# A change to a kernel

A Trainium2 kernel in Tile for eight cores. Each change is traced through the code before it is run; then its result is given, and at the end why.

## The inputs

From the reference program:

~~~python
kernel_name = 'mk_xattn_ffn_d1_seqx_r2_e29240'
~~~

The reference program's inputs, by name, type and shape, before any split over the cores:

~~~text
x: bfloat16 [16, 224, 512]
ctx_1024: bfloat16 [16, 750, 512]
L0_xattn_Wq: bfloat16 [512, 512]
L0_xattn_bq: bfloat16 [512]
L0_xattn_Wk: bfloat16 [512, 512]
L0_xattn_bk: bfloat16 [512]
L0_xattn_Wv: bfloat16 [512, 512]
L0_xattn_bv: bfloat16 [512]
L0_xattn_Wo: bfloat16 [512, 512]
L0_xattn_bo: bfloat16 [512]
L0_ffn_w_gate: bfloat16 [1408, 512]
L0_ffn_w_up: bfloat16 [1408, 512]
L0_ffn_w_down: bfloat16 [512, 1408]
~~~

## The kernel

This version passes the check below.

~~~python
import math
from contextlib import ExitStack
from concourse import bass, mybir
from concourse.masks import make_identity
from concourse.kernels.custom_comms.mesh import tile_mesh_allgather_device
BF = mybir.dt.bfloat16
F32 = mybir.dt.float32
I16 = mybir.dt.int16
I32 = mybir.dt.int32
A = mybir.AluOpType
AF = mybir.ActivationFunctionType
AX = mybir.AxisListType
NB, SQ, SK, D = 2, 224, 750, 512
TP = 112
KP = 125
NKT = 6
I = 1408
IH = 704
GROUPS = [list(range(8))]
SLOT = I + 6 * 128
LOOK = 3
SAFE = 2.0 ** 60
def input_shard_spec():
    all8 = ("core_a", "core_b", "hbm")
    quad = ("core_a", "core_b")
    return {
        "x": (all8, None, None),
        "ctx_1024": (all8, None, None),
        "L0_ffn_w_gate": ("hbm", quad),
        "L0_ffn_w_up": ("hbm", quad),
        "L0_ffn_w_down": (quad, "hbm"),
    }
def bcast(ap, n):
    return ap.unsqueeze(2).broadcast_to([ap.shape[0], ap.shape[1], n])
def kernel(tc, ins, outs):
    nc = tc.nc
    out = outs[0]
    PS = bass.MemoryType.PSUM
    with ExitStack() as stack:
        open_pool = lambda **k: stack.enter_context(tc.tile_pool(**k))
        cp = open_pool(name="const", bufs=1)
        wp = open_pool(name="work", bufs=2)
        psS = open_pool(name="pS", bufs=2, space=PS)
        psA = open_pool(name="pA", bufs=1, space=PS)
        psG = open_pool(name="pG", bufs=3, space=PS)
        early = ExitStack()
        ep = early.enter_context(tc.tile_pool(name="early", bufs=1))
        wnat = {}
        ctx = [ep.tile([KP, NKT, D], BF, name=f"ctx{b}") for b in range(NB)]
        xs = [cp.tile([TP, 2, D], BF, name=f"xin{b}") for b in range(NB)]
        cview = [ins["ctx_1024"][b].rearrange("(t p) d -> p t d", p=KP) for b in range(NB)]
        xview = [ins["x"][b].rearrange("(t p) d -> p t d", p=TP) for b in range(NB)]
        def load_w(name, eng, half):
            if name not in wnat:
                wnat[name] = ep.tile([128, 4, D], BF, name=f"nat_{name}")
            o = slice(2 * half, 2 * half + 2)
            src = ins[f"L0_xattn_{name}"][:, :].rearrange("(o p) c -> p o c", p=128)
            eng.dma_start(out=wnat[name][:, o, :], in_=src[:, o, :])
        bias_nat = cp.tile([16, 128], BF, name="bias_nat")
        def load_b(i, n, eng):
            eng.dma_start(out=bias_nat[4 * i:4 * i + 4, :], in_=ins[f"L0_xattn_{n}"].rearrange("(o p) -> o p", p=128))
        nc.scalar.dma_start(out=xs[0][:], in_=xview[0])
        load_b(0, "bq", nc.scalar)
        load_b(1, "bk", nc.scalar)
        nc.sync.dma_start(out=ctx[0][:, 0:2, :], in_=cview[0][:, 0:2, :])
        nc.sync.dma_start(out=ctx[0][:, 2:4, :], in_=cview[0][:, 2:4, :])
        load_w("Wk", nc.scalar, 0)
        nc.sync.dma_start(out=ctx[0][:, 4:6, :], in_=cview[0][:, 4:6, :])
        load_w("Wq", nc.sync, 0)
        load_w("Wv", nc.sync, 0)
        load_w("Wv", nc.sync, 1)
        W = ep.tile([128, I + IH], BF, name="Wffn")
        wg, wu, wd = ins["L0_ffn_w_gate"], ins["L0_ffn_w_up"], ins["L0_ffn_w_down"]
        Wgu = W[:, 0:I].rearrange("p (t c) -> p t c", c=128)
        nc.sync.dma_start(out=Wgu[:, 0:5, :], in_=wg[0:640, :].rearrange("(t p) c -> p t c", p=128))
        nc.sync.dma_start(out=Wgu[0:64, 5, :], in_=wg[640:704, :])
        nc.sync.dma_start(out=Wgu[64:128, 5, :], in_=wu[0:64, :])
        load_w("Wk", nc.sync, 1)
        load_w("Wq", nc.sync, 1)
        nc.sync.dma_start(out=Wgu[:, 6:11, :], in_=wu[64:704, :].rearrange("(t p) c -> p t c", p=128))
        nc.sync.dma_start(out=W[:, I:I + IH], in_=wd[:, :])
        nc.sync.dma_start(out=ctx[1][:], in_=cview[1])
        nc.sync.dma_start(out=xs[1][:], in_=xview[1])
        load_w("Wo", nc.sync, 0)
        load_w("Wo", nc.sync, 1)
        ident = cp.tile([128, 128], BF, name="ident")
        make_identity(nc, ident[:])
        load_b(2, "bv", nc.gpsimd)
        load_b(3, "bo", nc.gpsimd)
        bo_row = cp.tile([1, D], BF, name="bo_row")
        nc.gpsimd.dma_start(out=bo_row[:], in_=ins["L0_xattn_bo"].rearrange("(o p) -> o p", o=1))
        ones = cp.tile([128, 32], BF, name="ones")
        nc.vector.memset(ones[:], 1.0)
        ones_row = cp.tile([1, 128], BF, name="ones_row")
        nc.vector.memset(ones_row[:], 1.0)
        ones_f = cp.tile([128, 1], F32, name="ones_f")
        nc.vector.memset(ones_f[:], 1.0)
        mhalf = cp.tile([128, 2], F32, name="mhalf")
        nc.vector.memset(mhalf[:], -0.5)
        tasks = []
        def T(eng, fn, *deps, acq=(), rel=(), at=0, mode="full", lag=0):
            t = dict(eng=eng, fn=fn, deps=list(deps), acq=acq, rel=rel, at=at, mode=mode, lag=lag, id=len(tasks), users=[])
            for d in t["deps"]:
                d["users"].append(t)
            tasks.append(t)
            return t
        def order(slots):
            for t in reversed(tasks):
                t["rank"] = min(t["eng"].values()) + t["lag"] + max((u["rank"] + 150 for u in t["users"]), default=0)
            free = dict(slots)
            clock = {e: 0.0 for e in ("PE", "ACT", "DVE", "Pool", "SP")}
            mode = "full"
            left, done, out_, rels = list(tasks), {}, [], []
            while left:
                best = None
                for t in left:
                    if any(d["id"] not in done for d in t["deps"]):
                        continue
                    for e, ns in t["eng"].items():
                        ready = t["at"]
                        for d in t["deps"]:
                            end, de = done[d["id"]]
                            ready = max(ready, end + d["lag"] + (180 if de != e else (0 if e == "PE" else 127)))
                        start = max(ready, max(clock.values()) if e == "ALL" else clock[e])
                        if e == "ALL":
                            start = ready
                        avail = dict(free)
                        when = start
                        for r in t["acq"]:
                            if avail[r] > 0:
                                avail[r] -= 1
                                continue
                            nxt = sorted(x for x in rels if x[1] == r)
                            taken = sum(1 for q in t["acq"] if q == r) - free[r]
                            if len(nxt) < max(taken, 1):
                                when = None
                                break
                            when = max(when, nxt[max(taken, 1) - 1][0] + 150)
                        if when is None:
                            continue
                        if e == "PE" and t["mode"] != mode:
                            ns = ns + 109
                        key = (when, -t["rank"], t["id"])
                        fin = when + ns
                        if best is None or (key if best[1] is not t else (fin,)) < (best[0] if best[1] is not t else (best[3],)):
                            best = (key, t, e, fin, when)
                if best is None:
                    raise RuntimeError(f"no task can start: {free} {rels} {[(t['id'], t['acq'], t['eng']) for t in left if all(d['id'] in done for d in t['deps'])]}")
                _, t, e, fin, when = best
                for x in sorted(x for x in rels if x[0] + 150 <= when):
                    free[x[1]] += 1
                    rels.remove(x)
                for r in t["acq"]:
                    if free[r] > 0:
                        free[r] -= 1
                    else:
                        x = min(x for x in rels if x[1] == r)
                        rels.remove(x)
                for r in t["rel"]:
                    rels.append((fin, r))
                if e == "ALL":
                    for k in clock:
                        clock[k] = max(clock[k], when) + t["eng"]["ALL"]
                else:
                    clock[e] = fin
                    if e == "PE":
                        mode = t["mode"]
                done[t["id"]] = (fin, e)
                left.remove(t)
                out_.append((when, t["id"], t, e))
            out_.sort(key=lambda x: x[:2])
            return out_
        ENG = {"DVE": nc.vector, "ACT": nc.scalar, "Pool": nc.gpsimd}
        def evac(e, o, i):
            (nc.vector.tensor_copy if e == "DVE" else nc.scalar.copy)(o, i)
        def biased(e, o, i, bias):
            if e == "ACT":
                nc.scalar.activation(o, i, AF.Identity, bias=bias)
            else:
                nc.vector.tensor_scalar(o, i, bias, None, A.add)
        def act_ns(n):
            return 55 + 0.833 * n
        def ev32(n):
            return {"DVE": 70 + 1.04 * n, "ACT": act_ns(n)}
        def ev16(n):
            return {"DVE": 60 + 0.53 * n, "ACT": act_ns(n)}
        def mm(cols):
            return {"PE": cols / 1.95}
        R = {}
        WT, ctxTt, WTt = {}, {}, {}
        def transpose_w(name, o, at):
            if name not in WT:
                WT[name] = cp.tile([128, 4, D], BF, name=f"T_{name}")
            key = ("w", name, o)
            def pe(e):
                R[key] = ps = psG.tile([128, 4, 2, 128], BF, name="g")
                for o2 in range(2):
                    for c in range(4):
                        nc.tensor.transpose(ps[:, c, o2, :], wnat[name][:, o + o2, c * 128:(c + 1) * 128], ident[:])
            p = T(mm(8 * 128), pe, acq=("G",), at=at)
            q = T(ev16(1024), lambda e: evac(e, WT[name][:, :, o * 128:(o + 2) * 128], R.pop(key)[:].rearrange("p c o k -> p c (o k)")), p, rel=("G",))
            WTt[name, o] = WTt[name, o + 1] = q
        ctxT = cp.tile([128, 4, NB * SK], BF, name="ctxT")
        def transpose_ctx(b, t, at):
            key = ("c", b, t)
            def pe(e):
                R[key] = ps = psG.tile([128, 4, 2, 128], BF, name="g")
                for t2 in range(2):
                    for c in range(4):
                        nc.tensor.transpose(ps[:, c, t2, :KP], ctx[b][:, t + t2, c * 128:(c + 1) * 128], ident[:KP, :KP])
            def ev(e):
                evac(e, ctxT[:, :, b * SK + t * KP: b * SK + (t + 2) * KP].rearrange("p c (t k) -> p c t k", k=KP), R.pop(key)[:, :, :, :KP])
            p = T(mm(8 * 125), pe, acq=("G",), at=at)
            ctxTt[b, t] = T(ev16(1000), ev, p, rel=("G",))
        def layernorm(src, dst, *deps, at=0):
            k = len(tasks)
            st = wp.tile([TP, 6], F32, name=f"ln_st{k}", bufs=1)
            mv = wp.tile([TP, 2], F32, name=f"ln_mv{k}", bufs=1)
            rs = wp.tile([TP, 1], F32, name=f"ln_rs{k}", bufs=1)
            nm = wp.tile([TP, 1], F32, name=f"ln_nm{k}", bufs=1)
            def stats(e):
                nc.vector.bn_aggr(mv[:], st[:])
                nc.vector.tensor_scalar(rs[:], mv[:, 1:2], 1e-5, None, A.add)
            a = T({"DVE": 602}, lambda e: nc.vector.bn_stats(st[:], src()), *deps, at=at)
            b = T({"DVE": 272}, stats, a)
            c = T({"Pool": 505}, lambda e: nc.gpsimd.tensor_tensor(rs[:], rs[:], mhalf[:TP, :1], A.pow), b)
            d = T({"DVE": 71}, lambda e: nc.vector.scalar_tensor_tensor(nm[:], mv[:, 0:1], -1.0, rs[:], A.mult, A.mult), c)
            return T({"ACT": 707}, lambda e: nc.scalar.activation(dst(), src(), AF.Identity, bias=nm[:], scale=rs[:]), d)
        QT = cp.tile([128, 4, NB * SQ], BF, name="QT")
        KT = cp.tile([128, 4, NB * SK], BF, name="KT")
        V = cp.tile([KP, NB * NKT, D], BF, name="V")
        biasT = cp.tile([128, 16], F32, name="biasT")
        xnT, xnTt, Kt, Qt, Vt = {}, {}, {}, {}, {}
        def norm_x(b, at):
            xn = wp.tile([TP, 2, D], BF, name=f"xn{b}", bufs=1)
            xnT[b] = wp.tile([128, 4, 2 * TP], BF, name=f"xnT{b}", bufs=1)
            ln = [layernorm(lambda t=t: xs[b][:, t, :], lambda t=t: xn[:, t, :], at=at) for t in range(2)]
            def pe(e):
                R["x", b] = ps = psG.tile([128, 4, 2, TP], BF, name="g")
                for t in range(2):
                    for c in range(4):
                        nc.tensor.transpose(ps[:, c, t, :], xn[:, t, c * 128:(c + 1) * 128], ident[:TP, :TP])
            p = T(mm(8 * TP), pe, *ln, acq=("G",))
            xnTt[b] = T(ev16(896), lambda e: evac(e, xnT[b][:], R.pop(("x", b))[:].rearrange("p c t k -> p c (t k)")), p, rel=("G",))
        def proj_q(b, o):
            def pe(e):
                R["q", b, o] = pq = psG.tile([128, SQ], F32, name="g")
                for c in range(4):
                    nc.tensor.matmul(pq[:], WT["Wq"][:, c, o * 128:(o + 1) * 128], xnT[b][:, c, :], start=(c == 0), stop=(c == 3))
            p = T(mm(4 * SQ), pe, WTt["Wq", o], xnTt[b], bias_p, acq=("G",))
            Qt[b, o] = T({"DVE": 358, "ACT": act_ns(SQ)}, lambda e: biased(e, QT[:, o, b * SQ:(b + 1) * SQ], R.pop(("q", b, o))[:], biasT[:, o:o + 1]), p, bias_t, rel=("G",))
        def proj_k(b, o):
            Kt[b, o] = []
            for n in range(2):
                s = b * SK + n * 375
                def pe(e, s=s):
                    R["k", o, s] = pk = psG.tile([128, 375], F32, name="g")
                    for c in range(4):
                        nc.tensor.matmul(pk[:], WT["Wk"][:, c, o * 128:(o + 1) * 128], ctxT[:, c, s:s + 375], start=(c == 0), stop=(c == 3))
                p = T(mm(1500), pe, WTt["Wk", o], ctxTt[b, 2 * n], ctxTt[b, 2 * n + 2], bias_p, acq=("G",))
                Kt[b, o].append(T(
                    {"DVE": 516, "ACT": act_ns(375)},
                    lambda e, s=s: biased(e, KT[:, o, s:s + 375], R.pop(("k", o, s))[:], biasT[:, 4 + o:5 + o]), p, bias_t, rel=("G",)))
        def proj_v(b, t):
            i = b * NKT + t
            def pe(e):
                R["v", i] = pv = psG.tile([KP, D], F32, name="g")
                for c in range(4):
                    nc.tensor.matmul(pv[:], ctxT[:, c, i * KP:(i + 1) * KP], WT["Wv"][:, c, :], start=(c == 0), stop=(c == 3))
            p = T(mm(2048), pe, WTt["Wv", 0], WTt["Wv", 2], ctxTt[b, t // 2 * 2], acq=("G",))
            Vt[b, t] = T(ev32(512), lambda e: evac(e, V[:, i, :], R.pop(("v", i))[:]), p, rel=("G",))
        nblk = (I + IH) // 16
        every = cp.tile([128, 8, SLOT], BF, name="every")
        w_am = ep.tile([128, nblk], F32, name="w_am")
        w_sc = ep.tile([128, nblk], F32, name="w_sc")
        w_rs = ep.tile([128, nblk], F32, name="w_rs")
        Wfq = ep.tile([128, I + IH], BF, name="W_q")
        Wb = W[:, :].rearrange("p (b k) -> p b k", k=16)
        def quant_weights(j, at):
            n3 = 44
            sl = slice(j * n3, (j + 1) * n3)
            am, sc, rs = w_am[:, sl], w_sc[:, sl], w_rs[:, sl]
            key = ("wq", j)
            def scales(e):
                nc.vector.tensor_scalar(sc, am, 1.0 / 6.0, 1e-12, A.mult, A.max)
                nc.vector.reciprocal(rs, sc)
                nc.vector.tensor_scalar(rs, rs, 1.0 - 2.0 ** -20, None, A.mult)
            def scaled(e):
                R[key] = (ep.tile([128, n3, 16], F32, name="w_v", bufs=2), ep.tile([128, n3, 16], F32, name="w_e", bufs=2))
                nc.vector.tensor_tensor(R[key][0][:], Wb[:, sl, :], bcast(rs, 16), A.mult)
            def rounded(e):
                v, g = R[key]
                nc.gpsimd.tensor_tensor(v[:], v[:], g[:], A.add)
                nc.gpsimd.tensor_tensor(v[:], v[:], g[:], A.subtract)
                nc.gpsimd.tensor_tensor(Wfq[:, j * 704:(j + 1) * 704].rearrange("p (b k) -> p b k", k=16), v[:], bcast(sc, 16), A.mult)
            a = T({"DVE": 802}, lambda e: nc.vector.tensor_reduce(am, Wb[:, sl, :], AX.X, A.max, apply_absolute_value=True), at=at)
            a = T({"DVE": 782}, scales, a)
            a = T({"DVE": 802}, scaled, a, acq=("W",))
            a = T({"DVE": 435}, lambda e: nc.vector.tensor_scalar(R[key][1][:].bitcast(I32), R[key][0][:].bitcast(I32), 0x7F800000, None, A.bitwise_and), a)
            a = T({"DVE": 435}, lambda e: nc.vector.tensor_scalar(R[key][1][:], R[key][1][:], 1.0, 1.5 * 2.0 ** 22, A.max, A.mult), a)
            return T({"Pool": 4770}, rounded, a, rel=("W",))
        def share_weights(wq):
            send = ep.tile([128, SLOT], BF, name="send")
            nc.gpsimd.memset(send[:, I + 5 * 128:], 0.0)
            evs = []
            for t0, n, deps in ((0, 8, wq[:2]), (8, 8, wq[1:]), (16, 1, wq[2:])):
                w = 128 if n == 8 else 64
                def pe(e, t0=t0, n=n, w=w):
                    R["s", t0] = ps = psG.tile([w, n, 128], BF, name="g")
                    for t in range(n):
                        nc.tensor.transpose(ps[:, t, :], Wfq[:, (t0 + t) * 128:(t0 + t) * 128 + w], ident[:])
                p = T(mm(n * 128), pe, *deps, acq=("G",))
                evs.append(T(ev16(n * 128), lambda e, t0=t0, n=n, w=w: evac(
                    e, send[0:w, t0 * 128:(t0 + n) * 128], R.pop(("s", t0))[:].rearrange("p t k -> p (t k)")), p, rel=("G",)))
            return T({"Pool": 300}, lambda e: tile_mesh_allgather_device(
                tc, every[:], send[:], "R p f -> S p R f", replica_groups=GROUPS), *evs, lag=18000)
        OT = cp.tile([128, 4, NB * SQ], BF, name="OT")
        chk = cp.tile([128, 8], F32, name="chk")
        sscale = 1.0 / math.sqrt(32.0)
        OTt, exps, last_s, avs_t = {}, [], [], []
        def attention(b, o):
            prev = None
            for kp in range(3):
                key = ("P", b, o, kp)
                def scores(e, kp=kp, key=key):
                    R[key] = [psS.tile([128, 2, D], F32, name="s") for _ in range(2)]
                    for kk in range(2):
                        kt = b * NKT + 2 * kp + kk
                        for h in range(4):
                            nc.tensor.matmul(
                                R[key][h // 2][:KP, h % 2, kk * SQ:(kk + 1) * SQ],
                                KT[32 * h:32 * h + 32, o, kt * KP:(kt + 1) * KP],
                                QT[32 * h:32 * h + 32, o, b * SQ:(b + 1) * SQ],
                                start=True, stop=True,
                            )
                def exp(e, pr, key=key):
                    p = wp.tile([KP, 2, 2, SQ], BF, name="P", bufs=PBUFS)
                    nc.scalar.activation(
                        p[:].rearrange("p j k q -> p j (k q)"), R[key][pr][:KP, :, 0:2 * SQ], AF.Exp, scale=sscale
                    )
                    R[key][pr] = p
                def av(e, kp=kp, key=key):
                    if kp == 0:
                        R["av", b, o] = psA.tile([128, 2, SQ], F32, name="av")
                    acc, P = R["av", b, o], R.pop(key)
                    for kk in range(2):
                        kt = 2 * kp + kk
                        for which in range(2):
                            for h in range(4):
                                col = (o * 4 + h) * 32
                                lhsT = V[:, b * NKT + kt, col:col + 32] if which == 0 else ones[:KP, :]
                                nc.tensor.matmul(
                                    acc[32 * h:32 * h + 32, which, :], lhsT, P[h // 2][:, h % 2, kk, :],
                                    start=(kt == 0 and which == 0), stop=(kt == NKT - 1), skip_group_check=True,
                                )
                s = T(mm(448), scores, *Kt[b, o], Qt[b, o], *last_s, *avs_t[-LOOK:][:1] * (len(avs_t) >= LOOK), acq=("S", "S"), mode="row")
                last_s[:] = [s]
                ex = [T({"ACT": 798}, lambda e, pr=pr, f=exp: f(e, pr), s, rel=("S",), acq=("P",)) for pr in range(2)]
                exps.extend(ex)
                deps = ex + [Vt[b, 2 * kp], Vt[b, 2 * kp + 1]] + ([prev] if prev else [])
                prev = T(mm(896), av, *deps, acq=("A",) if kp == 0 else (), rel=("P", "P"), mode="col")
                avs_t.append(prev)
            def save(e):
                R["avs", b, o] = avs = wp.tile([128, 2, SQ], F32, name="avs", bufs=2)
                evac(e, avs[:], R.pop(("av", b, o))[:])
            def recip(e):
                R["rec", b, o] = rec = wp.tile([128, SQ], F32, name="rec", bufs=2)
                nc.vector.reciprocal(rec[:], R["avs", b, o][:, 1, :])
            def scale(e):
                avs, rec = R.pop(("avs", b, o)), R.pop(("rec", b, o))
                nc.vector.tensor_tensor(OT[:, o, b * SQ:(b + 1) * SQ], avs[:, 0, :], rec[:], A.mult)
                nc.vector.tensor_tensor_reduce(
                    avs[:, 0, :], avs[:, 1, :], rec[:], 1.0, 0.0, A.add, A.max, chk[:, 4 * b + o:4 * b + o + 1]
                )
            c = T(ev32(448), save, prev, rel=("A",), acq=("N",))
            d = T({"DVE": 1470}, recip, c)
            OTt[b, o] = T({"DVE": 620}, scale, d, rel=("N",))
        flags = [cp.tile([1, 1], I32, name=f"flag{b}") for b in range(NB)]
        def count_good(b):
            good = wp.tile([128, 4], F32, name="good", bufs=1)
            gsum = wp.tile([128, 1], F32, name="gsum", bufs=1)
            nc.vector.tensor_scalar(good[:], chk[:, 4 * b:4 * b + 4], SAFE, None, A.is_lt)
            nc.vector.tensor_reduce(gsum[:], good[:], AX.X, A.add)
            R["gsum", b] = gsum
        def sum_good(b):
            R["pf", b] = pf = psG.tile([1, 1], F32, name="g")
            nc.tensor.matmul(pf[:], R["gsum", b][:], ones_f[:], start=True, stop=True)
        def guard(b, sp):
            ok = nc.values_load(
                flags[b][0:1, 0:1], min_val=0, max_val=512,
                skip_runtime_bounds_check_because="the flag is a count of 512 comparisons and only steers a branch",
            )
            with tc.If(ok < 512):
                safe_attention(b, sp)
        def safe_attention(b, sp):
            with tc.For_i(0, 4, 1) as o, tc.For_i(0, 2, 1) as t:
                qst = sp.tile([128, TP], BF, name="qst", bufs=1)
                vst = sp.tile([KP, NKT, 128], BF, name="vst", bufs=1)
                ost = sp.tile([128, TP], BF, name="ost", bufs=1)
                nc.vector.tensor_copy(
                    qst[:], QT[:, bass.ds(o, 1), bass.ds(b * SQ + t * TP, TP)].rearrange("p a c -> p (a c)")
                )
                nc.vector.tensor_copy(vst[:], V[:, b * NKT:(b + 1) * NKT, bass.ds(o * 128, 128)])
                for h in range(4):
                    r = slice(32 * h, 32 * h + 32)
                    sc = sp.tile([TP, SK], F32, name="sc", bufs=1)
                    for n in range(2):
                        s = psG.tile([TP, 375], F32, name="g")
                        kst = sp.tile([128, 375], BF, name="kst", bufs=1)
                        ks = slice(b * SK + n * 375, b * SK + (n + 1) * 375)
                        nc.vector.tensor_copy(kst[:], KT[:, bass.ds(o, 1), ks].rearrange("p a c -> p (a c)"))
                        nc.tensor.matmul(s[:], qst[r, :], kst[r, :], start=True, stop=True)
                        nc.vector.tensor_copy(sc[:, n * 375:(n + 1) * 375], s[:])
                    mx = sp.tile([TP, 1], F32, name="mx", bufs=1)
                    nc.vector.tensor_reduce(mx[:], sc[:], AX.X, A.max)
                    nc.vector.tensor_scalar(mx[:], mx[:], -sscale, None, A.mult)
                    p = sp.tile([TP, SK], BF, name="p", bufs=1)
                    sm = sp.tile([TP, 1], F32, name="sm", bufs=1)
                    nc.scalar.activation(p[:], sc[:], AF.Exp, bias=mx[:], scale=sscale, accum_out=sm[:])
                    nc.vector.reciprocal(sm[:], sm[:])
                    nc.vector.tensor_scalar(p[:], p[:], sm[:], None, A.mult)
                    pt = psG.tile([KP, NKT, 128], BF, name="g")
                    for k in range(NKT):
                        nc.tensor.transpose(pt[:, k, :TP], p[:, k * KP:(k + 1) * KP], ident[:TP, :TP])
                    pT = sp.tile([KP, NKT, TP], BF, name="pT", bufs=1)
                    nc.vector.tensor_copy(pT[:], pt[:, :, :TP])
                    po = psG.tile([128, TP], F32, name="g")
                    for k in range(NKT):
                        nc.tensor.matmul(po[r, :], vst[:, k, r], pT[:, k, :], start=(k == 0), stop=(k == NKT - 1))
                    nc.vector.tensor_copy(ost[r, :], po[r, :])
                nc.vector.tensor_copy(
                    OT[:, bass.ds(o, 1), bass.ds(b * SQ + t * TP, TP)].rearrange("p a c -> p (a c)"), ost[:]
                )
        pools = {}
        def checkpoint(b, *before):
            a = T({"DVE": 280}, lambda e: count_good(b), *[OTt[b, o] for o in range(4)])
            p = T({"PE": 30}, lambda e: sum_good(b), a, acq=("G",))
            f = T({"DVE": 65}, lambda e: nc.vector.tensor_copy(flags[b][:], R.pop(("pf", b))[:]), p, rel=("G",))
            def emit(e):
                if "ffn" not in pools:
                    early.close()
                    pools["ffn"] = open_pool(name="ffn", bufs=2, reuse_waits="tile")
                guard(b, pools["ffn"])
            f["lag"] = 700
            return T({"ALL": 1000}, emit, f, *before, acq=("G",), rel=("G",))
        cvec = cp.tile([TP, D], F32, name="cvec")
        x1 = cp.tile([TP, 4, D], F32, name="x1")
        xqT = cp.tile([128, 4, 4 * TP], BF, name="xqT")
        xbt, xqTt = {}, {}
        def bias_const():
            bvr = wp.tile([128, 4, TP], BF, name="bvr", bufs=1)
            def pe(e):
                R["pc"] = pc = psG.tile([TP, D], F32, name="g")
                for c in range(4):
                    nc.tensor.matmul(pc[:], bvr[:, c, :], WT["Wo"][:, c, :], start=(c == 0), stop=False)
                nc.tensor.matmul(pc[:], ones_row[:, :TP], bo_row[:], start=False, stop=True)
            a = T({"Pool": 500}, lambda e: nc.gpsimd.tensor_copy(bvr[:], bcast(biasT[:, 8:12], TP)), bias_t)
            p = T(mm(2560), pe, a, WTt["Wo", 0], WTt["Wo", 2], acq=("G",))
            c = T(ev32(512), lambda e: evac(e, cvec[:], R.pop("pc")[:]), p, rel=("G",))
            for g in range(4):
                xbt[g] = T({"Pool": 1200}, lambda e, g=g: nc.gpsimd.tensor_tensor(
                    x1[:, g, :], xs[g // 2][:, g % 2, :], cvec[:], A.add), c, at=X_AT[g // 2])
        def quant(src, dst, nb, *deps, free=(), pre=None, pool="q"):
            n = nb * 16
            key = ("Q", len(tasks))
            v3 = lambda t: t.rearrange("p (b k) -> p b k", k=16)
            ratio = n / 704.0
            def absmax(e):
                fp = pools["ffn"]
                R[key] = [fp.tile([TP, nb], F32, name=f"q_{x}", bufs=QBUFS) for x in ("am", "sc", "rs")]
                R[key] += [fp.tile([TP, n], BF, name=f"q_{x}", bufs=QBUFS) for x in ("v", "e")]
                nc.vector.tensor_reduce(R[key][0][:], v3(src()), AX.X, A.max, apply_absolute_value=True)
            a = T({"DVE": 70 + 735 * ratio}, absmax, *deps, acq=("Q",))
            a = T({"DVE": 90}, lambda e: nc.vector.tensor_scalar(R[key][1][:], R[key][0][:], 1.0 / 6.0, 1e-12, A.mult, A.max), a)
            a = T({"DVE": 344 * ratio + 20}, lambda e: nc.vector.reciprocal(R[key][2][:], R[key][1][:]), a)
            a = T({"Pool": 1400 * ratio} if "v" in pool else {"DVE": 70 + 735 * ratio}, lambda e: ENG[e].tensor_tensor(
                v3(R[key][3][:]), v3(src()), bcast(R[key][2][:], 16), A.mult), a, rel=free)
            a = T({"DVE": 60 + 190 * ratio}, lambda e: nc.vector.tensor_scalar(
                R[key][4][:].bitcast(I16), R[key][3][:].bitcast(I16), 0x7F80, None, A.bitwise_and), a)
            a = T({"DVE": 60 + 190 * ratio}, lambda e: nc.vector.tensor_scalar(R[key][4][:], R[key][4][:], 1.0, 96.0, A.max, A.mult), a)
            a = T({"DVE": 65 + 370 * ratio}, lambda e: nc.vector.tensor_tensor(R[key][3][:], R[key][3][:], R[key][4][:], A.add), a)
            a = T({"DVE": 65 + 370 * ratio}, lambda e: nc.vector.tensor_tensor(R[key][3][:], R[key][3][:], R[key][4][:], A.subtract), a)
            def last(e):
                q = R.pop(key)
                ENG[e].tensor_tensor(v3(dst()), v3(q[3][:]), bcast(q[1][:], 16), A.mult)
            return T({"Pool": 1330 * ratio} if "q" in pool else {"DVE": 70 + 735 * ratio}, last, a, rel=("Q",), **(pre or {}))
        def wo_ln(g, ok):
            b = g // 2
            xn2 = wp.tile([TP, D], BF, name=f"xn2_{g}", bufs=1)
            xq = wp.tile([TP, D], BF, name=f"xq_{g}", bufs=1)
            def pe(e):
                R["wo", g] = po = psG.tile([TP, D], F32, name="g")
                for c in range(4):
                    nc.tensor.matmul(po[:], OT[:, c, g * TP:(g + 1) * TP], WT["Wo"][:, c, :], start=(c == 0), stop=(c == 3))
            def tr(e):
                R["xq", g] = ps = psG.tile([128, 4, TP], BF, name="g")
                for c in range(4):
                    nc.tensor.transpose(ps[:, c, :], xq[:, c * 128:(c + 1) * 128], ident[:TP, :TP])
            p = T(mm(2048), pe, ok, *[OTt[b, o] for o in range(4)], WTt["Wo", 0], WTt["Wo", 2], acq=("G",))
            a = T({"DVE": 602}, lambda e: nc.vector.tensor_tensor(x1[:, g, :], R.pop(("wo", g))[:], x1[:, g, :], A.add), p, xbt[g], rel=("G",))
            n = layernorm(lambda: x1[:, g, :], lambda: xn2[:], a)
            q = quant(lambda: xn2[:], lambda: xq[:], 32, n)
            p = T(mm(4 * TP), tr, q, acq=("G",))
            xqTt[g] = T(ev16(448), lambda e: evac(e, xqT[:, :, g * TP:(g + 1) * TP], R.pop(("xq", g))[:]), p, rel=("G",))
        def ffn(g, shared, after):
            ths = []
            for hh in range(2):
                k = (g, hh)
                def proj(e, base, act, name, k=k, hh=hh):
                    R["ps", k, base] = pg = psS.tile([TP, 2, D], F32, name="s")
                    for c in range(4):
                        for sub in range(2):
                            nc.tensor.matmul(
                                pg[:, sub, 0:352], xqT[:, c, g * TP:(g + 1) * TP],
                                every[:, 2 * c + hh, base + sub * 352:base + (sub + 1) * 352],
                                start=(c == 0), stop=(c == 3),
                            )
                def act(e, base, func, name, k=k):
                    R[name, k] = t = pools["ffn"].tile([TP, IH], BF, name=name, bufs=UBUFS)
                    nc.scalar.activation(t[:].rearrange("p (s c) -> p s c", s=2), R.pop(("ps", k, base))[:, :, 0:352], func)
                def hmul(e, k=k):
                    R["h", k] = h = pools["ffn"].tile([TP, IH], BF, name="h", bufs=2)
                    R["hq", k] = None
                    nc.vector.tensor_tensor(h[:], R.pop(("up", k))[:], R.pop(("sg", k))[:], A.mult)
                def hq(k=k):
                    R["hq", k] = t = pools["ffn"].tile([TP, IH], BF, name="hq", bufs=3)
                    return t[:]
                def tr(e, k=k):
                    R["th", k] = ps = psG.tile([128, 6, TP], BF, name="g")
                    t = R.pop(("hq", k))
                    for j in range(6):
                        w = 128 if j < 5 else 64
                        nc.tensor.transpose(ps[:w, j, :], t[:, j * 128:j * 128 + w], ident[:TP, :TP])
                def ev(e, k=k, hh=hh):
                    if ("hqT", g) not in R:
                        R["hqT", g] = pools["ffn"].tile([128, 2, 6, TP], BF, name="hqT", bufs=HBUFS)
                    ps, t = R.pop(("th", k)), R["hqT", g]
                    evac(e, t[:, hh, 0:5, :], ps[:, 0:5, :])
                    evac(e, t[0:64, hh, 5, :], ps[0:64, 5, :])
                done = []
                for base, func, name in ((0, AF.Silu, "sg"), (IH, AF.Identity, "up")):
                    p = T(mm(8 * 352), lambda e, a=(base, func, name), f=proj: f(e, *a), xqTt[g], shared, *after, acq=("S",))
                    done.append(T({"ACT": act_ns(704)}, lambda e, a=(base, func, name), f=act: f(e, *a), p, rel=("S",), acq=(name,)))
                m = T({"DVE": 435}, hmul, *done, acq=("h",), rel=("sg", "up"))
                q = quant(lambda k=k: R["h", k][:], hq, 44, m, free=("h",), pool=("vq", "vq", "q", "q")[g], pre=dict(acq=("hq",)))
                p = T(mm(6 * TP), tr, q, acq=("G",), rel=("hq",))
                if hh == 0:
                    ths.append(T({"ACT": 680}, ev, p, acq=("H",), rel=("G",)))
                else:
                    ths.append(T({"ACT": 680}, ev, p, ths[0], rel=("G",)))
            def down(e, hh):
                if hh == 0:
                    R["pd", g] = psA.tile([TP, D], F32, name="av")
                pd = R["pd", g]
                for j in range(6):
                    w = 128 if j < 5 else 64
                    rhs = every[:w, :, I + j * 128:I + (j + 1) * 128].rearrange("p (c two) k -> p c two k", two=2)[:, :, hh, :]
                    nc.tensor.matmul(pd[:], R["hqT", g][:w, hh, j, :], rhs, start=(hh == 0 and j == 0), stop=(hh == 1 and j == 5))
            def resid(e):
                R["og", g] = og = pools["ffn"].tile([TP, D], BF, name="og")
                nc.vector.tensor_tensor(og[:], R.pop(("pd", g))[:], x1[:, g, :], A.add)
            def gather(e):
                R["ga", g] = ga = pools["ffn"].tile([TP, 8, D], BF, name="ga")
                tile_mesh_allgather_device(tc, ga[:], R.pop(("og", g))[:], "R p f -> S p R f", replica_groups=GROUPS)
            def store(e):
                b, t = divmod(g, 2)
                ov = out[:, :, :].rearrange("(r b) (t p) d -> b t p r d", b=2, p=TP)
                nc.sync.dma_start(out=ov[b, t], in_=R.pop(("ga", g))[:])
            d = T(mm(3072), lambda e: down(e, 0), ths[0], acq=("A",))
            d = T(mm(3072), lambda e: down(e, 1), d, ths[1], rel=("H",))
            r = T({"DVE": 602}, resid, d, rel=("A",))
            t = T({"Pool": 400}, gather, r, lag=4000)
            T({"SP": 600}, store, t, lag=4000)
        PBUFS, QBUFS, UBUFS, HBUFS = 7, 4, 2, 3
        X_AT = (4000, 16000)
        def load_bias(e):
            R["pb"] = pb = psG.tile([128, 16], BF, name="g")
            nc.tensor.transpose(pb[:], bias_nat[:], ident[:16, :16])
        bias_p = T({"PE": 30}, load_bias, acq=("G",), at=6400)
        bias_t = T({"DVE": 81}, lambda e: nc.vector.tensor_copy(biasT[:], R.pop("pb")[:]), bias_p, rel=("G",))
        norm_x(0, X_AT[0])
        for t, at in zip((0, 2, 4), (3300, 4800, 6400)):
            transpose_ctx(0, t, at)
        transpose_w("Wk", 0, 5600)
        transpose_w("Wq", 0, 7200)
        transpose_w("Wv", 0, 8000)
        transpose_w("Wv", 2, 8800)
        transpose_w("Wk", 2, 10700)
        transpose_w("Wq", 2, 11500)
        wq = [quant_weights(j, at) for j, at in enumerate((9900, 12400, 12900))]
        for o in range(4):
            proj_k(0, o)
            proj_q(0, o)
        for t in range(NKT):
            proj_v(0, t)
        for o in range(4):
            attention(0, o)
        norm_x(1, X_AT[1])
        for t in (0, 2, 4):
            transpose_ctx(1, t, 15200)
        for o in range(4):
            proj_k(1, o)
            proj_q(1, o)
        for t in range(NKT):
            proj_v(1, t)
        for o in range(4):
            attention(1, o)
        transpose_w("Wo", 0, 16800)
        transpose_w("Wo", 2, 17600)
        bias_const()
        shared = share_weights(wq)
        ok0 = checkpoint(0, shared, WTt["Wo", 0], WTt["Wo", 2], ctxTt[1, 0], ctxTt[1, 2], ctxTt[1, 4])
        ok1 = checkpoint(1)
        for g in range(4):
            wo_ln(g, (ok0, ok1)[g // 2])
        for g in range(4):
            ffn(g, shared, last_s)
        stack.enter_context(tc.manual_schedule())
        slots = dict(G=3, S=2, A=1, P=PBUFS, N=2, W=2, Q=QBUFS, h=2, hq=3, sg=UBUFS, up=UBUFS, H=HBUFS)
        plan = order(slots)
        for _, _, t, e in plan:
            t["fn"](e)
~~~

## The check

Each version is built for the chip and then run in the instruction-level simulator with its race detector on. The run must end, and the outputs must be finite and agree with the reference within bounds. A version can fail by a data race, a semaphore race, a deadlock, NaN or inf, wrong values, a read of memory that it has not written, or a refusal by the build. The simulator fills memory that was never written with NaN and refuses most reads of bytes that still belong to an earlier tile. Tile gives a tile its slot at its first write; tiles of one tag take their slots in the order in which the code first writes them, while other ready work may be reordered; a deadlock over slots is found when the kernel is built.

## Change 1, to the kernel above

~~~diff
--- before.py
+++ after.py
@@ -393,6 +393,9 @@
             with tc.If(ok < 512):
                 safe_attention(b, sp)
         def safe_attention(b, sp):
+            u = psG.tile([128, D], F32, name="g")
+            s, po = u[:TP, 0:375], u[:, 0:TP]
+            pt = u[:KP, :].bitcast(BF).rearrange("p (k c) -> p k c", c=128)
             with tc.For_i(0, 4, 1) as o, tc.For_i(0, 2, 1) as t:
                 qst = sp.tile([128, TP], BF, name="qst", bufs=1)
                 vst = sp.tile([KP, NKT, 128], BF, name="vst", bufs=1)
@@ -405,12 +408,11 @@
                     r = slice(32 * h, 32 * h + 32)
                     sc = sp.tile([TP, SK], F32, name="sc", bufs=1)
                     for n in range(2):
-                        s = psG.tile([TP, 375], F32, name="g")
                         kst = sp.tile([128, 375], BF, name="kst", bufs=1)
                         ks = slice(b * SK + n * 375, b * SK + (n + 1) * 375)
                         nc.vector.tensor_copy(kst[:], KT[:, bass.ds(o, 1), ks].rearrange("p a c -> p (a c)"))
-                        nc.tensor.matmul(s[:], qst[r, :], kst[r, :], start=True, stop=True)
-                        nc.vector.tensor_copy(sc[:, n * 375:(n + 1) * 375], s[:])
+                        nc.tensor.matmul(s, qst[r, :], kst[r, :], start=True, stop=True)
+                        nc.vector.tensor_copy(sc[:, n * 375:(n + 1) * 375], s)
                     mx = sp.tile([TP, 1], F32, name="mx", bufs=1)
                     nc.vector.tensor_reduce(mx[:], sc[:], AX.X, A.max)
                     nc.vector.tensor_scalar(mx[:], mx[:], -sscale, None, A.mult)
@@ -419,12 +421,10 @@
                     nc.scalar.activation(p[:], sc[:], AF.Exp, bias=mx[:], scale=sscale, accum_out=sm[:])
                     nc.vector.reciprocal(sm[:], sm[:])
                     nc.vector.tensor_scalar(p[:], p[:], sm[:], None, A.mult)
-                    pt = psG.tile([KP, NKT, 128], BF, name="g")
                     for k in range(NKT):
                         nc.tensor.transpose(pt[:, k, :TP], p[:, k * KP:(k + 1) * KP], ident[:TP, :TP])
                     pT = sp.tile([KP, NKT, TP], BF, name="pT", bufs=1)
-                    nc.vector.tensor_copy(pT[:], pt[:, :, :TP])
-                    po = psG.tile([128, TP], F32, name="g")
+                    nc.vector.tensor_copy(pT[:], pt[:, :NKT, :TP])
                     for k in range(NKT):
                         nc.tensor.matmul(po[r, :], vst[:, k, r], pT[:, k, :], start=(k == 0), stop=(k == NKT - 1))
                     nc.vector.tensor_copy(ost[r, :], po[r, :])
@@ -502,6 +502,7 @@
             q = quant(lambda: xn2[:], lambda: xq[:], 32, n)
             p = T(mm(4 * TP), tr, q, acq=("G",))
             xqTt[g] = T(ev16(448), lambda e: evac(e, xqT[:, :, g * TP:(g + 1) * TP], R.pop(("xq", g))[:]), p, rel=("G",))
+        sent = []
         def ffn(g, shared, after):
             ths = []
             for hh in range(2):
@@ -569,7 +570,8 @@
             d = T(mm(3072), lambda e: down(e, 0), ths[0], acq=("A",))
             d = T(mm(3072), lambda e: down(e, 1), d, ths[1], rel=("H",))
             r = T({"DVE": 602}, resid, d, rel=("A",))
-            t = T({"Pool": 400}, gather, r, lag=4000)
+            t = T({"Pool": 400}, gather, r, *sent, lag=6000)
+            sent[:] = [t]
             T({"SP": 600}, store, t, lag=4000)
         PBUFS, QBUFS, UBUFS, HBUFS = 7, 4, 2, 3
         X_AT = (4000, 16000)
~~~

### Trace

1. Hunks, in order.
 - `safe_attention` head: one `psG` tile `u` [128, 512] F32, tag "g", created inside the `tc.If` and outside both `For_i`. Views: `s` [112, 375] F32, `po` [128, 112] F32, `pt` a BF view of 125 partitions.
 - Score loop: the `s = psG.tile(...)` is gone; matmul and copy use the view.
 - Transpose and AV part: the tiles `pt` and `po` are gone; the copy reads `pt[:, :NKT, :TP]`.
 - `sent = []` is a list in the scope of `kernel`.
 - `gather` task: it gains `*sent` as dependencies, its lag goes from 4000 to 6000, and `sent[:] = [t]` follows.

2. Shapes of the views. `u` is 512 × 4 = 2048 bytes per partition, one bank, and tag "g" already holds [128, 4, 2, 128] BF, also 2048 bytes. `u[:KP, :].bitcast(BF)` gives [125, 1024], and `c=128` gives k = 8. The loop uses k = 0..5, bytes 0 to 1535. `s` takes 1500 bytes and `po` 448. Everything stays in one bank. The printed kernel elsewhere bitcasts only between equal widths (F32 to I32, BF to I16); a halving on the contiguous last dimension is the ordinary meaning, but its implementation is not printed.

3. Operand legality. `nc.tensor.transpose(pt[:, k, :TP], p[...], ident[:TP, :TP])` writes BF from BF: in is [112, 125], out is [125, 112]. The Trainium skill's PSUM page says such a transpose fills 4-byte words in pairs, and here the runs are even and word aligned: 112 is even, and each k starts at 256·k bytes. VectorE only reads this PSUM view. `po[r, :]` indexes an access pattern, starting at partitions 0, 32, 64 and 96.

4. Do the shared bytes get overwritten early? Take h = 0, n = 0. PE writes `s`, and DVE copies it to `sc[:, 0:375]`. For n = 1, PE writes the same bytes; the tile history holds the DVE read, so this write waits. The six transposes overlap bytes of `s` and wait for the second copy; besides, they consume `p`, which comes from `sc` through the `Exp`. `po[r]` overwrites bytes of `pt`, but its `rhs` is `pT[:, k, :]`, written by the copy that reads `pt`. At h = 1, the matmul into `s` touches `po[0:32]`, which `ost[r, :]` copied; that read is an access of the same tile `u`, so the WAR edge holds. A middle head, h = 2, repeats the pattern, and so does h = 3. Across trips, the back edge is a drain and all-engine barrier, 8 trips in all. The chain is serial, and tracked.

5. Does accumulation inherit bits? Every score matmul has `start=True`, and `po` has `start=(k == 0)` on quadrant h, all columns it writes. The remaining five add in the same quadrant with no other write between them. Other quadrants of `po` keep old bytes but are never read: the copy is `po[r, :]`. Reads equal writes for `s` (112 × 375) and `pt` (125 × 6 × 112). No NaN from unwritten memory enters here.

6. Do different row tiles meet in one bank? Scores use rows `32h:32h+32`, AV uses 125 rows. Between each pair of such writes stands a DVE read of the earlier result, on which the later PE write waits, so PE completion of the first is implied. A collision is excluded by `nc.vector.tensor_copy(ost[r, :], po[r, :])` and the other copies.

7. Does `u` need more slots than planned? `checkpoint` has `acq=("G",), rel=("G",)`, one G. Formerly three tiles per head took turns; now one tile, `u`, takes one slot. With two G slots held by tasks in flight, one remains, which suffices. The first write of `u` lies in the inner loop although `tile()` is outside; its accessors all lie inside the `If`. How the builder places that allocation is not shown.

8. `sent`: is the name bound? `sent = []` stands in `kernel` before `def ffn`, and the first call is later. Call g = 0 unpacks nothing; g = 1 depends on gather 0; g = 3 on gather 2. No cycle arises, since each dependency is an earlier task.

9. Does the delay upset slots that the plan does not model? `og` has bufs=2, so `resid` 2 must follow gather 0, and `resid` 3 gather 1. Gather 1 may start at about r0 + 180 + 400 + 6000 + 127 = r0 + 6.7 µs. Tag A has one slot, so successive `resid` are apart by at least two downs (2 × 1575) plus waits and 602, about 4.2 µs; `resid` 3 is at r0 + 12.6 µs or later. `resid` 2 at r0 + 8.4 µs is far behind gather 0. Pool work of 1330 to 1400 ns per task leaves margin.

10. `ga` has bufs=2 too: gather 2 needs store 0. Store 0 is ready at gather 0's end + 6180; gather 2 starts at least two lags of 6000 after that end. Gather 3 needs store 1, ready at gather 1's end + 6180, while gather 3 lies more than 12 µs behind. The order holds, with more margin than the old lag gave by itself.

11. Ranks: the chain raises gather 0's rank most, then 1, 2, 3, so ties favour lower g. Can the planner stick on `sg`/`up` (2 each) or H = 3? The two projections of one (g, hh) become ready together, with near ranks and near ids, so pairs are taken together. A transpose waiting for H holds one G of three; downs of the three holders then proceed and release H. No stuck state appears, though the plan cannot be recomputed fully on paper. The plan moves only issue order and, for tasks that list two engines, the engine; Tile still builds the semaphores from accesses.

12. Weighing: no certain fault is found. The riskiest new access is the score matmul into `u` over the previous head's `po`, closed by the tracked `ost[r, :]` copy of the same tile. Remaining doubt lies in a tile declared outside a loop with its first write inside, the halving bitcast, and the altered plan. The forecast is a pass; a failure would most likely be a deadlock or refusal at build.

Verdict before the run: it passes the check (chance of passing: 74 in 100).

### Result

The version passed the check.

## Why change 1 passed

A near version deadlocked:

~~~text
concourse.bass_interp.DeadlockException: Deadlock detected!
Tile g_1162 (needed by I-1131, BassTileConditionalBlock from kernel.py::393) is waiting for a slot of tag 'g' (without tag= or offset=, a tile's tag is its name) of pool 'pG' (bufs=3); only 1 of that tag's slots is held (by g_1115), but this control-flow block can't start until as many are free as its body uses.
If the tiles on a line above must be live at the same time, raise bufs= for their tag or give some of them another tag.
Core 0, ins I-1306, InstTensorScalarPtr from kernel.py::180 deadlocked waiting for instruction I-1236, InstTensorCopy from kernel.py::411 to complete in instruction I-1306
[cut]
~~~

From that version to this one:

~~~diff
--- before.py
+++ after.py
@@ -394,4 +394,7 @@
                 safe_attention(b, sp)
         def safe_attention(b, sp):
+            u = psG.tile([128, D], F32, name="g")
+            s, po = u[:TP, 0:375], u[:, 0:TP]
+            pt = u[:KP, :].bitcast(BF).rearrange("p (k c) -> p k c", c=128)
             with tc.For_i(0, 4, 1) as o, tc.For_i(0, 2, 1) as t:
                 qst = sp.tile([128, TP], BF, name="qst", bufs=1)
@@ -406,10 +409,9 @@
                     sc = sp.tile([TP, SK], F32, name="sc", bufs=1)
                     for n in range(2):
-                        s = psG.tile([TP, 375], F32, name="g")
                         kst = sp.tile([128, 375], BF, name="kst", bufs=1)
                         ks = slice(b * SK + n * 375, b * SK + (n + 1) * 375)
                         nc.vector.tensor_copy(kst[:], KT[:, bass.ds(o, 1), ks].rearrange("p a c -> p (a c)"))
-                        nc.tensor.matmul(s[:], qst[r, :], kst[r, :], start=True, stop=True)
-                        nc.vector.tensor_copy(sc[:, n * 375:(n + 1) * 375], s[:])
+                        nc.tensor.matmul(s, qst[r, :], kst[r, :], start=True, stop=True)
+                        nc.vector.tensor_copy(sc[:, n * 375:(n + 1) * 375], s)
                     mx = sp.tile([TP, 1], F32, name="mx", bufs=1)
                     nc.vector.tensor_reduce(mx[:], sc[:], AX.X, A.max)
@@ -420,10 +422,8 @@
                     nc.vector.reciprocal(sm[:], sm[:])
                     nc.vector.tensor_scalar(p[:], p[:], sm[:], None, A.mult)
-                    pt = psG.tile([KP, NKT, 128], BF, name="g")
                     for k in range(NKT):
                         nc.tensor.transpose(pt[:, k, :TP], p[:, k * KP:(k + 1) * KP], ident[:TP, :TP])
                     pT = sp.tile([KP, NKT, TP], BF, name="pT", bufs=1)
-                    nc.vector.tensor_copy(pT[:], pt[:, :, :TP])
-                    po = psG.tile([128, TP], F32, name="g")
+                    nc.vector.tensor_copy(pT[:], pt[:, :NKT, :TP])
                     for k in range(NKT):
                         nc.tensor.matmul(po[r, :], vst[:, k, r], pT[:, k, :], start=(k == 0), stop=(k == NKT - 1))
~~~

The tightest place is the demand of the `tc.If` block on tag "g" of `psG`, which has bufs=3. The message states the rule: a control-flow block "can't start until as many are free as its body uses". The task that emits the guard plans only `acq=("G",), rel=("G",)`, one slot.

In the near version the body created `s`, `pt` and `po` from tag "g". Its block waited while `g_1115` held just one slot, so the body's demand exceeded the two left; all three slots of the tag is the likely count. The rest of the ring is cut. A likely reading is that the holder's release waited on DVE behind work of the block's own body: the printed I-1306 is the `tensor_scalar` in `biased`, which empties a "g" tile, and the I-1236 it waits for is the `kst` copy in that body. The kernel at the top has the same body and passed; the near version adds only the `sent` lines to it, so the changed plan probably put the block where a "g" tile was still held.

In this version `u = psG.tile([128, D], F32, name="g")` is the body's only tile of that tag, and `s`, `po` and `pt` are views of its one 2048-byte bank. The block needs one slot, which agrees with the plan and leaves two for tasks in flight. The views share bytes safely because each PE write follows the DVE copy that reads the earlier contents: into `sc`, `pT` and `ost`.

On a chip. No chip run of this version is shown, and a pass in the simulator leaves that open.

The trace in hindsight. The forecast was right. Step 7 decided it: one G planned, one used, two slots left over. It did not know that the block reserves its body's whole demand before it starts, which the message supplies; "Formerly three tiles per head took turns" is false as a count: four tiles per head were made, `s` twice, `pt` and `po` once each, from three sites. Step 9's "successive `resid` are apart by at least two downs (2 × 1575) plus waits and 602, about 4.2 µs" is planner arithmetic and slightly high as a least gap: 3150 + 602 = 3752 ns, plus the planner's waits of 150 for the slot and 180 to DVE, is 4082 ns, so `resid` 2 and 3 come at about 8.2 and 12.2 µs at the earliest; the order it draws still holds. Steps 2, 7 and 11 left the bitcast, the allocation before the loops and the plan open; the pass settles the allocation and the plan for the build and simulator, and shows that the build accepts the bitcast; whether the run took the `tc.If` arm, and so used the views' values, is not shown.

To carry over. When a Tile conditional block's body uses tiles of a tag shared with code outside, count the slots its whole body needs against bufs and against what surrounding work may hold as it starts. Where one tile replaces several, check that each overwrite follows the read of the earlier contents.
